# A change to a kernel

A Trainium2 kernel in raw Bass. Each change is traced through the code before it is run; then its result is given, and at the end why.

## The inputs

The reference program's inputs, by name, type and shape:

~~~text
x: float32 [4096, 128]
adj: float32 [4096, 4096]
L0_gnn_kernel: float32 [128, 128]
L0_gnn_bias: float32 [128]
L0_gnn_beta: float32 [4096]
L1_gnn_H_v: float32 [128, 1]
L2_gnn_W: float32 [128, 256]
L2_gnn_b: float32 [128]
L3_gnn_Wq: float32 [128, 128]
L3_gnn_bq: float32 [128]
L3_gnn_Wk: float32 [128, 128]
L3_gnn_bk: float32 [128]
L3_gnn_Wv: float32 [128, 128]
L3_gnn_bv: float32 [128]
L3_gnn_Ws: float32 [128, 128]
L3_gnn_bs: float32 [128]
L3_gnn_Wb: float32 [384, 1]
~~~

## The kernel

This version passes the check below. Parts that the changes do not touch are left out, as marked.

~~~python
from contextlib import ExitStack
import numpy as np
import concourse.bass as bass
from concourse import mybir
F32 = mybir.dt.float32
BF16 = mybir.dt.bfloat16
I32 = mybir.dt.int32
ALU = mybir.AluOpType
ACT = mybir.ActivationFunctionType
AX = mybir.AxisListType
P = 128
N = 4096
T = N // P
# ... lines 14 to 18 left out
H = 4
C = P // H
NC = N // P
QC = 4
# ... lines 23 to 28 stand in the diff
SCALE = float(np.float32(1.0) / np.float32(np.sqrt(C)))
def build(nc, x, adj_rows, k0, b0, beta, hv, w2, b2, wq, bq, wkvs, bkvs, wb, out, h1_table, h2_table, kv_table, adj_table):
    ctx = ExitStack()
    with ctx:
        def sb(name, shape, dt=F32):
            return ctx.enter_context(nc.sbuf_tensor(name, shape, dt))
        def sem(name):
            return ctx.enter_context(nc.semaphore(name))
        x_sb = sb("x_sb", [P, T, P])
# ... lines 38 to 42 left out
        ident = sb("ident", [P, P])
# ... lines 44 to 46 left out
        w2_sb = sb("w2_sb", [P, 2, P])
# ... lines 48 to 54 left out
        wb_bc = sb("wb_bc", [P, 3 * P])
        hv_bc = sb("hv_bc", [P, P])
        hmask = sb("hmask", [P, H])
        h_t = sb("h_t", [P, 2, P + 1])
# ... lines 59 to 61 left out
        work = sb("work", [P, 31240])
# ... lines 63 to 71 left out
        seen = sb("seen", [P, TB, T])
# ... lines 73 to 79 stand in the diff
        chunk = sb("chunk", [P, TB, T], BF16)
        more = sb("more", [P, TB, NP])
        ends4 = sb("ends4", [P, TB])
        last_end = sb("last_end", [P, 1])
# ... lines 84 to 90 stand in the diff
        qval = sb("qval", [P, 4, 3])
        qdiag = sb("qdiag", [P, 3, P])
        quad_col = sb("quad_col", [P, 3 * P], I32)
# ... lines 94 to 101 left out
        upd = work[:, 22528:23040].rearrange("p (t f) -> p t f", t=TB)
        upd2 = work[:, 23040:23552].rearrange("p (t f) -> p t f", t=TB)
        inv = work[:, 23552:23556]
# ... lines 105 to 144 stand in the diff
        link_q = sem("link_q")
# ... lines 146 to 148 left out
        bounds_ready = sem("bounds_ready")
# ... lines 150 to 152 left out
        qv_ready = sem("qv_ready")
# ... lines 154 to 162 stand in the diff
        lgT_ready = sem("lgT_ready")
        lg_done = sem("lg_done")
        mx_ready = {k: sem(f"mx_ready{k}") for k in (1, 3)}
        e_ready = {k: sem(f"e_ready{k}") for k in (1, 3)}
        al_ready = {k: sem(f"al_ready{k}") for k in (1, 3)}
# ... lines 168 to 170 left out
        pv_done = {k: sem(f"pv_done{k}") for k in (1, 2, 3)}
        pv_read = {k: sem(f"pv_read{k}") for k in (1, 2, 3)}
        w_done = sem("w_done")
# ... lines 174 to 184 left out
        z_ready = sem("z_ready")
# ... lines 186 to 201 stand in the diff
        slot_summed = [sem(f"slot_summed{q}") for q in range(NQ)]
# ... lines 203 to 220 left out
        def wait(eng, s, value):
            if isinstance(value, int) and value <= 0:
                return
            eng.wait_ge(s, value)
        def settle(eng):
            eng.nop(nofuse=True)
        def each_tile(eng, body, n=T):
            body(0, 0)
            body(1, 1)
# ... lines 230 to 240 stand in the diff
            def __init__(self, dve, s, per, turn=0):
                self.dve, self.s, self.per, self.base, self.n = dve, s, per, per * turn, 0
            def __call__(self, ins):
                self.n += 1
                assert self.n <= self.per
                ins.then_inc(self.s, 1)
                self.dve.wait_ge(self.s, self.base + self.n)
                settle(self.dve)
            def end(self):
                assert self.n == self.per, self.n
        @block.sync
        def _(sp):
            sp.dma_start(x_sb[:, :, :], x.rearrange("(t p) f -> p t f", p=P)).then_inc(ld, 16)
# ... lines 254 to 271 left out
            with sp.Fori(1, NB) as nb:
                for q in range(NQ):
                    sp.wait_ge(slot_used[q] if q < NQ - 1 else agg_done, nb)
                    sp.wait_ge(slot_summed[q], nb)
                    sp.dma_start(ring[:, q, :, :], block_rows(nb, q)).then_inc(slot_full[q], 16)
            sp.wait_ge(cst, 7)
            for table, width in ((h1_table, P + 1), (h2_table, P), (kv_table, 2 * P)):
                for lo in range(0, width, P):
                    hi = min(width, lo + P)
                    sp.dma_start(table[N:N + 1, lo:hi], zeros[0:1, 0:hi - lo]).then_inc(pads, 16)
            def store_rows(k):
# ... lines 283 to 285 left out
                with sp.Fori(0, T // 2) as i:
                    for b in range(2):
                        sp.wait_ge(ready, 2 * i + b + 1)
                        sp.dma_start(table[bass.ds((2 * i + b) * P, P), :], row[:, b, :]).then_inc(row_stored[k][b], 16)
            def adj_read(eng, k, q):
# ... lines 291 to 304 stand in the diff
            load_adj(1)
# ... lines 306 to 309 left out
            with sp.Fori(0, 4) as i:
                sp.wait_ge(state_reset[3], 8 * i + 10)
                sp.dma_start(out[bass.ds(i * (N // 4), N // 4), :].rearrange("(t p) f -> p t f", p=P),
                             x_sb[:, bass.ds(8 * i, 8), :]).then_inc(fin_out, 16)
            sp.wait_ge(fin_out, 64)
        @block.gpsimd
        def _(pool):
            for s in primed:
                pool.sem_inc(s, 1)
            nc.gpsimd.iota(iota_s[:, :, :], [[1, P], [0, T]], 0, 0, True).then_inc(iotas, 1)
            nc.gpsimd.iota(iota_c[:, :, :], [[1, NC], [0, T]], 0, 0, True).then_inc(iotas, 1)
            nc.gpsimd.iota(iota_m[:, :], [[1, T]], 0, 0, True).then_inc(iotas, 1)
            nc.gpsimd.iota(iota_p[:, :], [[1, 1]], 0, 1, True).then_inc(iotas, 1)
# ... lines 323 to 332 stand in the diff
            nc.gpsimd.memset(ident[:, :], 0.0).then_inc(cst, 1)
# ... lines 334 to 339 left out
            nc.gpsimd.affine_select(out=hmask[:, :], in_=hmask[:, :], compare_op=ALU.is_ge, fill=0.0,
                                    base=0, pattern=[[-C, H]], channel_multiplier=1).then_inc(cst, 1)
            pool.wait_ge(cst, 6)
            nc.gpsimd.affine_select(out=hmask[:, :], in_=hmask[:, :], compare_op=ALU.is_ge, fill=0.0,
                                    base=C - 1, pattern=[[C, H]], channel_multiplier=-1).then_inc(cst, 1)
            nc.gpsimd.memset(node_idx[:, T, :], N).then_inc(padded, 1)
            nc.gpsimd.memset(adj_idx[:, T, :], ZERO_ROW).then_inc(padded, 1)
# ... lines 347 to 353 stand in the diff
                    nc.gpsimd.tensor_copy(stage[:, 0, :], adj_idx[:, bass.ds(t, 1), bass.ds(QC * j, QC)]
# ... lines 355 to 357 left out
                    for c in range(QC):
                        nc.gpsimd.indirect_dma_start(
                            out=ag[:, c, :], out_offset=None, in_=adj_rows,
                            in_offset=bass.IndirectOffsetOnAxis(ap=stage[:, 0, c:c + 1], axis=0)).then_inc(ag_full, 16)
# ... lines 362 to 372 left out
            pool.wait_ge(bounds_ready, 2)
            gather_adj(T)
# ... lines 375 to 381 stand in the diff
                    pool.wait_ge(staged[k], q + 1)
                    settle(pool)
                    for c in range(QC):
# ... lines 385 to 399 stand in the diff
        @block.scalar
        def _(act):
            def normalise(k):
# ... lines 403 to 405 left out
                def relu(t, b):
                    if k in (0, 2, 3):
                        wait(act, tr_done[k], t - 1)
# ... lines 409 to 414 left out
                    nc.scalar.activation(h_t[:, b, 0:P], x_sb[:, t, :], ACT.Relu, bias=nmean[:, bass.ds(t, 1)],
                                         scale=rstd[:, bass.ds(t, 1)]).then_inc(ht_ready[k], 1)
# ... lines 417 to 420 left out
            with act.Fori(0, NB) as nb:
                act.wait_ge(agg_done, nb + 1)
# ... lines 423 to 456 stand in the diff
                    nc.scalar.activation(eT[:, c, :, :], ps[:, 5, :].rearrange("p (h n) -> p h n", h=H),
                                         ACT.Copy).then_inc(eT_out[3], 1)
                act.wait_ge(pv_done[3], q + 3)
                act.wait_ge(o_done, q + 1)
# ... lines 461 to 475 stand in the diff
                ins.then_inc(stat_done[k], 1)
            def moments(k, count):
                if count is not None:
                    dve.wait_ge(stat_done[k], count)
# ... lines 480 to 495 left out
            def node_terms(k):
                def tile(t, b):
                    dve.wait_ge(ht_ready[k], t + 1)
                    if k == 0:
# ... lines 500 to 506 stand in the diff
                    dve.wait_ge(tr_done[k], t + 1)
                    wait(dve, proj_done[k], t - 1)
                    nc.vector.tensor_copy(hT[:, b, :], ps[:, b, 0:P]).then_inc(hT_ready[k], 1)
                    dve.wait_ge(proj_done[k], t + 1)
# ... lines 511 to 563 left out
            def lists(nb, j):
# ... lines 565 to 573 left out
                link(nc.vector.scalar_tensor_tensor(idxf[:, 1, :], got[:, 0, :], float(TB), idxf[:, 1, :], ALU.mult, ALU.add))
                nc.vector.tensor_tensor(node_idx[:, n, :], idxf[:, 0, :], got[:, 1, :], ALU.add)
                nc.vector.scalar_tensor_tensor(adj_idx[:, n, :], got[:, 1, :], float(T * TB), idxf[:, 1, :], ALU.mult,
# ... lines 577 to 583 stand in the diff
                link(nc.vector.tensor_tensor(qcmp[:, :, :], ends_in, nums, ALU.is_le))
                link(nc.vector.tensor_reduce(tile, qcmp[:, :, :], AX.X, ALU.add))
# ... lines 586 to 596 left out
                for n, (v, table) in enumerate(((col, quad_col), (tile, quad_tile), (last, quad_last))):
                    if n:
                        dve.wait_ge(qv_done, n)
                    for c in range(3):
                        ins = nc.vector.tensor_scalar(qdiag[:, c, :], ident[:, :], v[:, c:c + 1], None, ALU.mult)
# ... lines 602 to 610 stand in the diff
                if q == 0:
# ... lines 612 to 651 left out
            nc.vector.memset(bounds[:, 0:1], 0.0).then_inc(bounds_ready, 1)
            dve.wait_ge(bounds_ready, 1)
# ... lines 654 to 661 left out
            lists(NB - 1, 1)
# ... lines 663 to 669 stand in the diff
            number_quads()
            old, best, total, want = sm[:, 0:1], sm[:, 1:2], sm[:, 2:3], sm[:, 3:4]
            def reset(k, turn):
                m, tot = (sm[:, 0:1], sm[:, 2:3]) if k == 1 else (sm[:, 0:4], sm[:, 8:12])
                nc.vector.memset(acc, 0.0)
                nc.vector.memset(tot, 0.0)
# ... lines 676 to 687 stand in the diff
                for c in range(QC):
# ... lines 689 to 742 stand in the diff
                dve.wait_ge(pv_read[2], q + 3)
                settle(dve)
                with dve.If(quad_value(dve, quad_last, q, 1) == 1):
                    t = quad_value(dve, quad_tile, q, T - 1)
                    link = Link(dve, link_e[2], 2, t)
                    dve.wait_ge(w_done, t + 1)
                    nc.vector.tensor_copy(aggS, acc).then_inc(agg_ready, 1)
# ... lines 750 to 772 stand in the diff
                nc.vector.tensor_tensor(qz[:, b, :, :], qT[:, bass.ds(t * P, P)].rearrange("p (a n) -> p a n", a=1)
                                        .to_broadcast([P, H, P]), hmask[:, :].rearrange("p (h a) -> p h a", a=1)
                                        .to_broadcast([P, H, P]), ALU.mult).then_inc(qz_ready, 1)
                dve.wait_ge(agT_done, q + 2)
                dve.wait_ge(s_read, H * q + 1)
                nc.vector.tensor_scalar(neg, ps[:, 1, :], 0.0, NEG, ALU.is_equal, ALU.mult).then_inc(neg_ready, 1)
                dve.wait_ge(neg_ready, q + 2)
                if not isinstance(q, int):
                    dve.wait_ge(eT_done[3], QC * q - QC + 1)
                for h in range(H):
                    dve.wait_ge(s_done, H * q + h + 2)
                    settle(dve)
# ... lines 785 to 791 stand in the diff
                link(nc.vector.tensor_tensor(best3, old3, want3[:, b, :], ALU.max))
                nc.vector.tensor_scalar(nbest[:, b, :], best3, -SCALE, None, ALU.mult)
                link(nc.vector.tensor_tensor(grown[:, b, :], old3, best3, ALU.subtract))
# ... lines 795 to 801 stand in the diff
                    dve.wait_ge(pv_done[3], q + 2)
                    nc.vector.tensor_copy(eT[:, c, :, :], ps[:, 6, :].rearrange("p (h n) -> p h n", h=H)).then_inc(eT_outd, 1)
                dve.wait_ge(al_ready[3], q + 2)
                dve.wait_ge(e_ready[3], H * q + H + 2)
                link(nc.vector.tensor_tensor(total3, total3, alpha[:, b, :], ALU.mult))
                link(nc.vector.tensor_tensor(total3, total3, part[:, b, :], ALU.add))
                heads = acc.rearrange("p (h c) -> p h c", h=H)
                link(nc.vector.tensor_tensor(heads, heads, per_head(alpha[:, b, :]), ALU.mult))
                link.end()
                dve.wait_ge(o_done, q + 2)
                nc.vector.tensor_tensor(acc, acc, ps[:, 7, P:2 * P], ALU.add).then_inc(pv_read[3], 1)
                dve.wait_ge(pv_read[3], q + 3)
                settle(dve)
            def finish3(t):
# ... lines 816 to 819 left out
                link(nc.vector.tensor_copy(fin, xr[:, t, :]))
                link(nc.vector.tensor_tensor(o.rearrange("p (c h) -> p h c", h=H), acc.rearrange("p (h c) -> p h c", h=H),
# ... lines 822 to 828 stand in the diff
                        link(ins)
                ins.then_inc(z_ready, 1)
# ... lines 831 to 855 stand in the diff
# ... lines 856 to 860 left out
                    wait(pe, hT_ready[k], t - 1)
                    nc.tensor.transpose(ps[:, b, 0:P], h_t[:, b, 0:P], ident[:, :]).then_inc(tr_done[k], 1)
                    pe.wait_ge(hT_ready[k], t + 1)
# ... lines 864 to 924 left out
            mm(ps[:, 6, 0:P], zeros[:, :], ident[:, :], start=False, stop=True).then_inc(mean_done, 1)
            for n in range(3):
                pe.wait_ge(qv_ready, n + 1)
                if n:
                    pe.wait_ge(link_q, 12 + n)
# ... lines 930 to 983 stand in the diff
                ins.then_inc(agT_done, 1)
                pe.wait_ge(kT_out, q + 2)
                pe.wait_ge(qz_ready, q + 2)
# ... lines 987 to 994 stand in the diff
                    pe.wait_ge(eT_outd if c % 2 else eT_out[3], 2 * q + c // 2 + 1)
                    for h in range(H):
                        ins = nc.tensor.transpose(ps[:, 5 + c % 2, h * P:(h + 1) * P], e[:, b, h, c * P:(c + 1) * P],
                                                  ident[:, :])
                    ins.then_inc(eT_done[3], 1)
                pe.wait_ge(pv_read[3], q + 2)
                for h in range(H):
                    for c in range(QC):
                        if h == 0:
                            pe.wait_ge(eT_outd if c % 2 else eT_out[3], 2 * q + c // 2 + 2)
                        ins = mm(ps[C * h:C * h + C, 7, 0:P], kvg[:, b, c, P + C * h:P + C * h + C], eT[:, c, h, :],
                                 start=(c == 0), stop=(c == QC - 1))
# ... lines 1007 to 1014 stand in the diff
# ... lines 1015 to 1028 left out
    out = nc.dram_tensor("out_x", (N, P), F32, kind="ExternalOutput").ap()
# ... lines 1030 to 1036 stand in the diff
    return r.results[0]["out_x"]
~~~

## The check

Each version is built for the chip and then run in the instruction-level simulator with its race detector on. The run must end, and the outputs must be finite and agree with the reference within bounds. A version can fail by a data race, a semaphore race, a deadlock, NaN or inf, wrong values, a read of memory that it has not written, or a refusal by the build. The simulator fills memory that was never written with NaN and refuses most reads of bytes that still belong to an earlier tile. The race detector takes semaphore waits and drains, with what follows from them, as order. Queue order serves between TensorE's matmuls and transposes, except in the row-tile case below; on another engine it does not order a compute instruction's write after an earlier compute instruction's read, whatever the distance. It also counts as data races, when nothing orders them, two engines on one PSUM bank and 32-partition quadrant, reads included; two matmuls from different row tiles of one tiling mode into one bank and quadrant; and two Pool instructions in which different Q7 cores both read or both write the same 16 partitions, the cores being counted from each operand's start partition. A wait on an engine's compute instruction covers its earlier compute instructions. Most reads of SBUF or PSUM bytes last written under another tensor's name are refused, padding included.

## Change 1, to the kernel above

~~~diff
--- before.py
+++ after.py
@@ -23,6 +23,9 @@
 QW = QC * P
 NP = N // QW
 QUADS = T * NP
+NBUF = 3
+STEPS = -(-QUADS // NBUF)
+BEHIND = NBUF + 1
 ZERO_ROW = NB * P * T * TB
 EPS = 1e-5
 NEG = -1e30
@@ -73,7 +76,7 @@
         flag = sb("flag", [P, TB, T], BF16)
         pos = sb("pos", [P, TB, T])
         run = sb("run", [P, TB, T])
-        stage = sb("stage", [P, 2, QC], I32)
+        stage = sb("stage", [P, NBUF, QC], I32)
         posi = sb("posi", [P, TB, T], I32)
         sloti = sb("sloti", [P, TB, T], I32)
         slot = sb("slot", [P, TB, T], BF16)
@@ -84,7 +87,9 @@
         quads = sb("quads", [P, TB])
         ends = sb("ends", [P, T + 1])
         bounds = sb("bounds", [P, T + 2], I32)
-        halves = sb("halves", [P, 2], I32)
+        step_at = sb("step_at", [P, STEPS])
+        steps = sb("steps", [P, 1])
+        stepsi = sb("stepsi", [P, 1], I32)
         qnum = sb("qnum", [P, 3])
         qnum1 = sb("qnum1", [P, 3])
         qcmp = sb("qcmp", [P, 3, T])
@@ -105,40 +110,30 @@
         ag = work[:, 30728:31240].rearrange("p (c n) -> p c n", c=QC)
         onehot = work[:, 23560:27656].bitcast(BF16).rearrange("p (b s m) -> p b s m", b=2, s=P)
         coded = work[:, 27656:30728].bitcast(BF16).rearrange("p (b v c m) -> p b v c m", b=2, v=3, c=NC)
-        ac = work[:, 0:1024].rearrange("p (b c n) -> p b c n", b=2, c=QC)
-        hg = work[:, 1024:3088].rearrange("p (b c f) -> p b c f", b=2, c=QC, f=258)
-        hg1 = work[:, 1024:2056].rearrange("p (b c f) -> p b c f", b=2, c=QC)
-        hg2 = work[:, 1024:2048].rearrange("p (b c f) -> p b c f", b=2, c=QC)
-        kvg = work[:, 1024:3072].rearrange("p (b c f) -> p b c f", b=2, c=QC)
-        neg = work[:, 3088:3600]
-        lgT = work[:, 3600:4624].rearrange("p (b c n) -> p b c n", b=2, c=QC)
-        e = work[:, 4624:8720].rearrange("p (b h m) -> p b h m", b=2, h=H)
-        eT = work[:, 8720:10768].rearrange("p (c h n) -> p c h n", c=QC, h=H)
-        kT = work[:, 10768:11280]
-        qz = work[:, 11280:12304].rearrange("p (b h n) -> p b h n", b=2, h=H)
-        acc = work[:, 12304:12432]
-        outT = work[:, 12432:12560]
-        o = work[:, 12560:12688]
-        dif = work[:, 12688:12816]
-        junk = work[:, 12816:13328]
-        fin = work[:, 13328:13456]
-        hmean = work[:, 13456:13584]
-        sm = work[:, 13584:13712]
-        aggS = work[:, 13712:13840]
-        kvrow = work[:, 13840:14352].rearrange("p (b f) -> p b f", b=2)
+        ac = work[:, 0:1536].rearrange("p (b c n) -> p b c n", b=NBUF, c=QC)
+        hg1 = work[:, 1536:3084].rearrange("p (b c f) -> p b c f", b=NBUF, c=QC)
+        hg2 = work[:, 1536:3072].rearrange("p (b c f) -> p b c f", b=NBUF, c=QC)
+        kvg = work[:, 1536:4608].rearrange("p (b c f) -> p b c f", b=NBUF, c=QC)
+        neg = work[:, 4608:5120]
+        lgT = work[:, 5120:6656].rearrange("p (b c n) -> p b c n", b=NBUF, c=QC)
+        e = work[:, 6656:12800].rearrange("p (b h m) -> p b h m", b=NBUF, h=H)
+        eT = work[:, 12800:14848].rearrange("p (c h n) -> p c h n", c=QC, h=H)
+        kT = work[:, 14848:15360]
+        acc, outT, o, dif, fin, hmean, sm, aggS = (work[:, 15360 + P * n:15360 + P * n + P] for n in range(8))
+        qz = work[:, 16384:17920].rearrange("p (b h n) -> p b h n", b=NBUF, h=H)
+        junk = work[:, 24576:24704]
+        kvrow = work[:, 24704:25216].rearrange("p (b f) -> p b f", b=2)
         qT = work[:, 20480:24576]
         xr = h_sb
         ps = ctx.enter_context(nc.psum_tensor("ps", [P, 8, 512], F32))
         ld = sem("ld")
         iotas = sem("iotas")
-        seen_done = sem("seen_done")
         flag_ready = sem("flag_ready")
         place_done = sem("place_done")
         place_read = sem("place_read")
         coded_ready = sem("coded_ready")
         list_done = sem("list_done")
         list_read = sem("list_read")
-        lists_ready = sem("lists_ready")
         link_i = sem("link_i")
         link_t = sem("link_t")
         link_l = sem("link_l")
@@ -154,9 +149,9 @@
         qv_done = sem("qv_done")
         tables_ready = sem("tables_ready")
         row_stored = {k: [sem(f"row_stored{k}_{b}") for b in range(2)] for k in (1, 2, 3)}
-        ac_full = {k: [sem(f"ac_full{k}_{b}") for b in range(2)] for k in (1, 2, 3)}
-        hg_full = {k: [sem(f"hg_full{k}_{b}") for b in range(2)] for k in (1, 2, 3)}
-        link_a = {k: sem(f"link_a{k}") for k in (1, 2, 3)}
+        ac_full = {k: [sem(f"ac_full{k}_{b}") for b in range(NBUF)] for k in (1, 2, 3)}
+        hg_full = {k: [sem(f"hg_full{k}_{b}") for b in range(NBUF)] for k in (1, 2, 3)}
+        link_a = sem("link_a")
         link_e = {k: sem(f"link_e{k}") for k in (1, 2, 3)}
         state_reset = {k: sem(f"state_reset{k}") for k in (1, 2, 3)}
         mean_done = sem("mean_done")
@@ -186,16 +181,15 @@
         ez_ready = sem("ez_ready")
         fin_out = sem("fin_out")
         cst = sem("cst")
-        chain = sem("chain")
         block = ctx.enter_context(nc.Block())
-        stat_done = [sem(f"stat_done{k}") for k in range(4)]
+        stat_done = [sem(f"stat_done{k}") for k in range(2)]
         ln_ready = [sem(f"ln_ready{k}") for k in range(4)]
         var_ready = [sem(f"var_ready{k}") for k in range(4)]
         std_ready = [sem(f"std_ready{k}") for k in range(4)]
         ht_ready = [sem(f"ht_ready{k}") for k in range(4)]
-        tr_done = [sem(f"tr_done{k}") for k in range(4)]
-        hT_ready = [sem(f"hT_ready{k}") for k in range(4)]
-        proj_done = [sem(f"proj_done{k}") for k in range(4)]
+        tr_done = {k: sem(f"tr_done{k}") for k in (0, 2, 3)}
+        hT_ready = {k: sem(f"hT_ready{k}") for k in (0, 2, 3)}
+        proj_done = {k: sem(f"proj_done{k}") for k in (0, 2, 3)}
         post_done = [sem(f"post_done{k}") for k in range(4)]
         slot_full = [sem(f"slot_full{q}") for q in range(NQ)]
         slot_used = [sem(f"slot_used{q}") for q in range(NQ)]
@@ -230,11 +224,21 @@
             with eng.Fori(1, n // 2) as i:
                 body(2 * i, 0)
                 body(2 * i + 1, 1)
-        def two_by_two(eng, body):
-            steps = eng.value_load(halves[0:1, 0:1], min_val=1, max_val=QUADS // 2)
-            with eng.Fori(0, steps) as i:
-                body(2 * i, 0)
-                body(2 * i + 1, 1)
+        class Quad:
+            def __init__(self, turn, b):
+                self.turn, self.b, self.q = turn + b // NBUF, b % NBUF, NBUF * turn + b
+            def ahead(self, n):
+                turn = self.turn + (self.b + n) // NBUF if (self.b + n) // NBUF else self.turn
+                return Quad(turn, (self.b + n) % NBUF)
+        def each_quad(eng, body):
+            last = eng.value_load(stepsi[0:1, 0:1], min_val=1, max_val=STEPS)
+            with eng.Fori(0, last) as i:
+                for b in range(NBUF):
+                    body(Quad(i, b))
+        def adj_loaded(eng, k, g):
+            eng.wait_ge(ac_full[k][g.b], 16 * (g.turn + 1))
+        def nodes_gathered(eng, k, g):
+            eng.wait_ge(hg_full[k][g.b], 16 * QC * (g.turn + 1))
         def quad_value(eng, table, q, most):
             return eng.value_load(table[0:1, bass.ds(q, 1)], min_val=0, max_val=most)
         class Link:
@@ -291,14 +295,16 @@
                 s, n = {1: (lgT_ready, 1), 2: (pv_done[2], 2), 3: (agT_done, 1)}[k]
                 eng.wait_ge(s, q + n)
             def load_adj(k):
-                def load(q, b):
+                def load(g):
+                    q, b = g.q, g.b
                     sp.dma_start(ac[:, b, :, :], adj_table[bass.ds(q * P, P), :]
                                  .rearrange("p (c n) -> p c n", c=QC)).then_inc(ac_full[k][b], 16)
-                def step(q, b):
-                    adj_read(sp, k, q)
-                    load(q + 1, 1 - b)
-                load(0, 0)
-                two_by_two(sp, step)
+                def step(g):
+                    adj_read(sp, k, g.q)
+                    load(g.ahead(NBUF - 1))
+                for b in range(NBUF - 1):
+                    load(Quad(0, b))
+                each_quad(sp, step)
             store_rows(1)
             sp.wait_ge(tables_ready, 1)
             sp.wait_ge(ag_all, 1)
@@ -323,10 +329,11 @@
             nc.gpsimd.iota(iota_j[:, :, :], [[0, TB], [QW, NP]], 0, 0, True).then_inc(iotas, 1)
             nc.gpsimd.iota(row0[:, :], [[P * T * TB, NB], [1, TB]], -ZERO_ROW, 0, True).then_inc(iotas, 1)
             nc.gpsimd.iota(qnum[:, :], [[P, 3]], 0, 1, True).then_inc(iotas, 1)
+            nc.gpsimd.iota(step_at[:, :], [[NBUF, STEPS]], 0, 0, True).then_inc(iotas, 1)
             nc.gpsimd.memset(ones_b[:, :], 1.0).then_inc(iotas, 1)
             nc.gpsimd.memset(tri[:, :], 1.0).then_inc(iotas, 1)
             nc.gpsimd.memset(gate[:, :, :], 1.0).then_inc(iotas, 1)
-            pool.wait_ge(iotas, 10)
+            pool.wait_ge(iotas, 11)
             nc.gpsimd.memset(gate[:, :, 0:1], 0.0).then_inc(iotas, 1)
             nc.gpsimd.affine_select(out=tri[:, :], in_=tri[:, :], compare_op=ALU.is_gt, fill=0.0,
                                     base=0, pattern=[[1, P]], channel_multiplier=-1).then_inc(iotas, 1)
@@ -347,7 +354,7 @@
             pool.wait_ge(padded, 2)
             def gather_adj(t):
                 first = pool.value_load(bounds[0:1, bass.ds(t, 1)], min_val=0, max_val=QUADS)
-                end = pool.value_load(bounds[0:1, bass.ds(t + 1, 1)], min_val=1, max_val=QUADS + 2)
+                end = pool.value_load(bounds[0:1, bass.ds(t + 1, 1)], min_val=1, max_val=QUADS + BEHIND)
                 with pool.Fori(first, end) as q:
                     j = nc.s_assert_within(q - first, 0, NP - 1,
                                            skip_runtime_bounds_check_because="a tile has at most N neighbours")
@@ -375,7 +382,8 @@
             pool.sem_inc(ag_all, 1)
             def gather_nodes(k):
                 rows, table = {1: (hg1, h1_table), 2: (hg2, h2_table), 3: (kvg, kv_table)}[k]
-                def gather(q, b):
+                def gather(g):
+                    q, b = g.q, g.b
                     column = quad_value(pool, quad_col, q, T * NC)
                     nc.gpsimd.tensor_copy(stage[:, b, :], node_idx[:, :, :].rearrange("p t c -> p (t c)")[:, bass.ds(column, QC)]
                                           ).then_inc(staged[k], 1)
@@ -385,15 +393,16 @@
                         nc.gpsimd.indirect_dma_start(
                             out=rows[:, b, c, :], out_offset=None, in_=table,
                             in_offset=bass.IndirectOffsetOnAxis(ap=stage[:, b, c:c + 1], axis=0)).then_inc(hg_full[k][b], 16)
-                def step(q, b):
-                    pool.wait_ge(pv_done[k], q + 2)
+                def step(g):
+                    pool.wait_ge(pv_done[k], g.q + 2)
                     settle(pool)
-                    gather(q + 1, 1 - b)
+                    gather(g.ahead(NBUF - 1))
                 pool.wait_ge(tables_ready, 1)
                 for b in range(2):
                     pool.wait_ge(row_stored[k][b], 16 * (T // 2))
-                gather(0, 0)
-                two_by_two(pool, step)
+                for b in range(NBUF - 1):
+                    gather(Quad(0, b))
+                each_quad(pool, step)
             pool.wait_ge(pads, 16 * 5)
             for k in (1, 2, 3):
                 gather_nodes(k)
@@ -423,34 +432,37 @@
                 act.wait_ge(up_done, 1 + nb)
                 nc.scalar.activation(aggT[:, :], ps[:, 0, :], ACT.Copy).then_inc(agg_out, 1)
             normalise(1)
-            def exps1(q, b):
+            def exps1(g):
+                q, b = g.q, g.b
                 act.wait_ge(mx_ready[1], q + 2)
                 act.wait_ge(eT_done[1], q + 1)
                 act.wait_ge(pv_read[1], q + 1)
-                nc.scalar.activation(sm[:, 10 + b:11 + b], sm[:, 6 + b:7 + b], ACT.Exp).then_inc(al_ready[1], 1)
+                nc.scalar.activation(sm[:, 12 + b:13 + b], sm[:, 4 + b:5 + b], ACT.Exp).then_inc(al_ready[1], 1)
                 nc.scalar.activation(e[:, b, 0, :], ps[:, b, :], ACT.Exp, bias=sm[:, 8 + b:9 + b],
-                                     accum_out=sm[:, 12 + b:13 + b]).then_inc(e_ready[1], 1)
+                                     accum_out=sm[:, 16 + b:17 + b]).then_inc(e_ready[1], 1)
                 act.wait_ge(eT_done[1], q + 2)
                 act.wait_ge(pv_done[1], q + 2)
-                nc.scalar.activation(eT[:, :, 0, :], ps[:, 2, :].rearrange("p (c n) -> p c n", c=QC),
+                nc.scalar.activation(eT[:, :, 0, :], ps[:, 3, :].rearrange("p (c n) -> p c n", c=QC),
                                      ACT.Copy).then_inc(eT_out[1], 1)
             use_exp()
             act.wait_ge(tables_ready, 1)
-            two_by_two(act, exps1)
+            each_quad(act, exps1)
             normalise(2)
             normalise(3)
-            def keys(q, b):
+            def keys(g):
+                q, b = g.q, g.b
                 act.wait_ge(kT_done, q + 2)
                 act.wait_ge(s_done, H * q + 1)
                 nc.scalar.activation(kT[:, :], ps[:, 0, :], ACT.Copy).then_inc(kT_out, 1)
-            def step3(q, b):
-                keys(q + 1, 1 - b)
+            def step3(g):
+                q, b = g.q, g.b
+                keys(g.ahead(1))
                 act.wait_ge(mx_ready[3], q + 2)
                 act.wait_ge(pv_read[3], q + 1)
-                nc.scalar.activation(sm[:, 28 + 4 * b:32 + 4 * b], sm[:, 12 + 4 * b:16 + 4 * b], ACT.Exp, scale=SCALE).then_inc(al_ready[3], 1)
+                nc.scalar.activation(sm[:, 36 + 4 * b:40 + 4 * b], sm[:, 12 + 4 * b:16 + 4 * b], ACT.Exp, scale=SCALE).then_inc(al_ready[3], 1)
                 for h in range(H):
-                    nc.scalar.activation(e[:, b, h, :], e[:, b, h, :], ACT.Exp, bias=sm[:, 20 + 4 * b + h:21 + 4 * b + h],
-                                         scale=SCALE, accum_out=sm[:, 36 + 4 * b + h:37 + 4 * b + h]).then_inc(e_ready[3], 1)
+                    nc.scalar.activation(e[:, b, h, :], e[:, b, h, :], ACT.Exp, bias=sm[:, 24 + 4 * b + h:25 + 4 * b + h],
+                                         scale=SCALE, accum_out=sm[:, 48 + 4 * b + h:49 + 4 * b + h]).then_inc(e_ready[3], 1)
                 for c in (0, 2):
                     act.wait_ge(eT_done[3], QC * q + c + 2)
                     act.wait_ge(pv_done[3], q + 2)
@@ -461,15 +473,15 @@
                 nc.scalar.activation(outT[:, :], ps[:, 7, 0:P], ACT.Copy).then_inc(oT_out, 1)
                 with act.If(quad_value(act, quad_last, q, 1) == 1):
                     act.wait_ge(z_ready, quad_value(act, quad_tile, q, T - 1) + 1)
-                    nc.scalar.activation(sm[:, 55:56], sm[:, 54:55], ACT.Exp, scale=-1.0).then_inc(ez_ready, 1)
+                    nc.scalar.activation(sm[:, 75:76], sm[:, 74:75], ACT.Exp, scale=-1.0).then_inc(ez_ready, 1)
             use_exp()
-            keys(0, 0)
-            two_by_two(act, step3)
+            keys(Quad(0, 0))
+            each_quad(act, step3)
         @block.vector
         def _(dve):
             dve.wait_ge(ld, 16 * NLD)
             dve.wait_ge(cst, 7)
-            dve.wait_ge(iotas, 12)
+            dve.wait_ge(iotas, 13)
             def row_stats(k, nb):
                 for j in range(TB):
                     ins = nc.vector.bn_stats(stats[:, TB * nb + j, :], x_sb[:, TB * nb + j, :])
@@ -500,7 +512,7 @@
                         nc.vector.tensor_copy(h_sb[:, t, :], h_t[:, b, 0:P]).then_inc(ht_copied, 1)
                     if k == 1:
                         wait(dve, post_done[1], t)
-                        nc.vector.tensor_tensor_reduce(out=junk[:, 0:P], in0=h_t[:, b, 0:P], in1=hv_bc[:, :], scale=1.0,
+                        nc.vector.tensor_tensor_reduce(out=junk, in0=h_t[:, b, 0:P], in1=hv_bc[:, :], scale=1.0,
                                                        scalar=0.0, op0=ALU.mult, op1=ALU.add,
                                                        accum_out=h_t[:, b, P:P + 1]).then_inc(post_done[1], 1)
                         return
@@ -577,7 +589,7 @@
                                                ALU.add).then_inc(list_read, 1)
                 link.end()
             def number_quads():
-                link = Link(dve, link_q, 16)
+                link = Link(dve, link_q, 17)
                 ends_in = ends[:, 1:T + 1].rearrange("p (a t) -> p a t", a=1).to_broadcast([P, 3, T])
                 nums = qnum[:, :].rearrange("p (c a) -> p c a", a=1).to_broadcast([P, 3, T])
                 tile, begin, col, last = (qval[:, n, :] for n in range(4))
@@ -602,9 +614,10 @@
                     ins.then_inc(qv_ready, 1)
                     dve.wait_ge(qv_done, n + 1)
                     link(nc.vector.tensor_copy(table[:, :], ps[:, 1, 0:3 * P]))
-                link(nc.vector.tensor_scalar(halves[:, 1:2], ends[:, T:T + 1], 1.0, None, ALU.add))
+                link(nc.vector.tensor_scalar(step_at[:, :], step_at[:, :], ends[:, T:T + 1], None, ALU.is_lt))
+                link(nc.vector.tensor_reduce(steps[:, :], step_at[:, :], AX.X, ALU.add))
                 link.end()
-                nc.vector.tensor_scalar(halves[:, 0:1], halves[:, 1:2], 1, None, ALU.logical_shift_right).then_inc(tables_ready, 1)
+                nc.vector.tensor_copy(stepsi[:, :], steps[:, :]).then_inc(tables_ready, 1)
                 dve.wait_ge(tables_ready, 1)
             def reduce_slot(nb, q):
                 dve.wait_ge(slot_full[q], 16 * nb + 16 if not isinstance(nb, int) else 16 * (nb + 1))
@@ -663,7 +676,7 @@
             code(NB - 1, 3)
             lists(NB - 1, 2)
             lists(NB - 1, 3)
-            nc.vector.tensor_scalar(bounds[:, T + 1:T + 2], ends[:, T:T + 1], 2.0, None, ALU.add).then_inc(bounds_ready, 1)
+            nc.vector.tensor_scalar(bounds[:, T + 1:T + 2], ends[:, T:T + 1], float(BEHIND), None, ALU.add).then_inc(bounds_ready, 1)
             dve.wait_ge(bounds_ready, 2)
             moments(1, NB)
             node_terms(1)
@@ -676,12 +689,13 @@
                 nc.vector.memset(m, -3.0e38).then_inc(state_reset[k], 1)
                 dve.wait_ge(state_reset[k], turn + 2)
                 settle(dve)
-            def logits(q, b):
-                dve.wait_ge(ac_full[1][b], 8 * (q - b) + 16)
-                dve.wait_ge(hg_full[1][b], 32 * (q - b) + 64)
+            def logits(g):
+                q, b = g.q, g.b
+                adj_loaded(dve, 1, g)
+                nodes_gathered(dve, 1, g)
                 dve.wait_ge(lgT_ready, q + 1)
                 wait(dve, lg_done, q)
-                link = Link(dve, link_a[1], 1, q)
+                link = Link(dve, link_a, 1, q)
                 link(nc.vector.tensor_scalar(neg, ac[:, b, :, :].rearrange("p c n -> p (c n)"), 0.0, NEG,
                                              ALU.is_equal, ALU.mult))
                 link.end()
@@ -689,54 +703,58 @@
                     ins = nc.vector.scalar_tensor_tensor(lgT[:, b, c, :], ac[:, b, c, :], hg1[:, b, c, P:P + 1],
                                                          neg[:, c * P:(c + 1) * P], ALU.mult, ALU.add)
                 ins.then_inc(lgT_ready, 1)
-            def maxima(q, b):
+            def maxima(g):
+                q, b = g.q, g.b
                 dve.wait_ge(lg_done, q + 2)
                 dve.wait_ge(al_ready[1], q + 1)
                 link = Link(dve, link_m[1], 3, q)
                 link(nc.vector.tensor_reduce(want, ps[:, b, :], AX.X, ALU.max))
                 link(nc.vector.tensor_tensor(best, old, want, ALU.max))
                 nc.vector.tensor_scalar(sm[:, 8 + b:9 + b], best, -1.0, None, ALU.mult)
-                link(nc.vector.tensor_tensor(sm[:, 6 + b:7 + b], old, best, ALU.subtract))
+                link(nc.vector.tensor_tensor(sm[:, 4 + b:5 + b], old, best, ALU.subtract))
                 link.end()
                 nc.vector.tensor_copy(old, best).then_inc(mx_ready[1], 1)
                 dve.wait_ge(mx_ready[1], q + 2)
-            def add_up(q, b):
+            def add_up(g):
+                q, b = g.q, g.b
                 dve.wait_ge(al_ready[1], q + 2)
                 dve.wait_ge(e_ready[1], q + 3)
-                nc.vector.scalar_tensor_tensor(total, total, sm[:, 10 + b:11 + b], sm[:, 12 + b:13 + b], ALU.mult, ALU.add)
+                nc.vector.scalar_tensor_tensor(total, total, sm[:, 12 + b:13 + b], sm[:, 16 + b:17 + b], ALU.mult, ALU.add)
                 dve.wait_ge(pv_done[1], q + 3)
-                nc.vector.scalar_tensor_tensor(acc, acc, sm[:, 10 + b:11 + b], ps[:, 4 + b, 0:P], ALU.mult,
+                nc.vector.scalar_tensor_tensor(acc, acc, sm[:, 12 + b:13 + b], ps[:, 4 + b, 0:P], ALU.mult,
                                                ALU.add).then_inc(pv_read[1], 1)
                 dve.wait_ge(pv_read[1], q + 3)
                 settle(dve)
             def finish1(t):
                 link = Link(dve, link_e[1], 7, t)
-                link(nc.vector.reciprocal(sm[:, 14:15], total))
-                link(nc.vector.tensor_scalar(sm[:, 15:16], old, 0.5 * NEG, None, ALU.is_gt))
-                link(nc.vector.tensor_tensor(sm[:, 14:15], sm[:, 14:15], sm[:, 15:16], ALU.mult))
-                link(nc.vector.tensor_scalar(sm[:, 16:17], sm[:, 15:16], -1.0, 1.0, ALU.mult, ALU.add))
-                link(nc.vector.scalar_tensor_tensor(fin, acc, sm[:, 14:15], x_sb[:, t, :], ALU.mult, ALU.add))
-                link(nc.vector.scalar_tensor_tensor(o, hmean, sm[:, 16:17], fin, ALU.mult, ALU.add))
+                link(nc.vector.reciprocal(sm[:, 20:21], total))
+                link(nc.vector.tensor_scalar(sm[:, 21:22], old, 0.5 * NEG, None, ALU.is_gt))
+                link(nc.vector.tensor_tensor(sm[:, 20:21], sm[:, 20:21], sm[:, 21:22], ALU.mult))
+                link(nc.vector.tensor_scalar(sm[:, 22:23], sm[:, 21:22], -1.0, 1.0, ALU.mult, ALU.add))
+                link(nc.vector.scalar_tensor_tensor(fin, acc, sm[:, 20:21], x_sb[:, t, :], ALU.mult, ALU.add))
+                link(nc.vector.scalar_tensor_tensor(o, hmean, sm[:, 22:23], fin, ALU.mult, ALU.add))
                 nc.vector.bn_stats(stats[:, t, :], o)
                 link(nc.vector.tensor_copy(x_sb[:, t, :], o))
                 link.end()
                 reset(1, t + 1)
-            def step1(q, b):
-                logits(q + 1, 1 - b)
-                maxima(q, b)
-                add_up(q, b)
+            def step1(g):
+                q, b = g.q, g.b
+                logits(g.ahead(1))
+                maxima(g)
+                add_up(g)
                 with dve.If(quad_value(dve, quad_last, q, 1) == 1):
                     finish1(quad_value(dve, quad_tile, q, T - 1))
             dve.wait_ge(mean_done, T + 1)
             nc.vector.tensor_scalar(hmean, ps[:, 6, 0:P], 1.0 / N, None, ALU.mult).then_inc(post_done[1], 1)
             dve.wait_ge(post_done[1], T + 1)
             reset(1, 0)
-            logits(0, 0)
-            two_by_two(dve, step1)
+            logits(Quad(0, 0))
+            each_quad(dve, step1)
             dve.wait_ge(state_reset[1], T + 2)
             moments(2, None)
             node_terms(2)
-            def step2(q, b):
+            def step2(g):
+                q, b = g.q, g.b
                 dve.wait_ge(pv_done[2], q + 3)
                 dve.wait_ge(state_reset[2], quad_value(dve, quad_tile, q, T - 1) + 2)
                 nc.vector.tensor_tensor(acc, acc, ps[:, b, 0:P], ALU.add).then_inc(pv_read[2], 1)
@@ -750,23 +768,24 @@
                     dve.wait_ge(agg_ready, t + 2)
                     nc.vector.memset(acc, 0.0).then_inc(state_reset[2], 1)
                     dve.wait_ge(w_done, t + 2)
-                    link(nc.vector.tensor_tensor(fin, ps[:, 2, 0:P], selfterm[:, t, :], ALU.add))
+                    link(nc.vector.tensor_tensor(fin, ps[:, 3, 0:P], selfterm[:, t, :], ALU.add))
                     link(nc.vector.scalar_tensor_tensor(o, fin, 0.0, x_sb[:, t, :], ALU.max, ALU.add))
                     nc.vector.bn_stats(stats[:, t, :], o)
                     link.end()
                     nc.vector.tensor_copy(x_sb[:, t, :], o).then_inc(w_read, 1)
             nc.vector.memset(acc, 0.0).then_inc(state_reset[2], 1)
-            two_by_two(dve, step2)
+            each_quad(dve, step2)
             dve.wait_ge(w_read, T + 1)
             moments(3, None)
             node_terms(3)
             old3, best3, total3 = sm[:, 0:4], sm[:, 4:8], sm[:, 8:12]
-            grown, nbest, alpha, part, want3 = (sm[:, 12 + 8 * n:20 + 8 * n].rearrange("p (b h) -> p b h", b=2)
+            grown, nbest, alpha, part, want3 = (sm[:, 12 + 12 * n:24 + 12 * n].rearrange("p (b h) -> p b h", b=NBUF)
                                                 for n in range(5))
-            z = [sm[:, 52:53], sm[:, 53:54], sm[:, 54:55]]
-            ez, nb_, some, rl = sm[:, 55:56], sm[:, 56:57], sm[:, 60:64], sm[:, 64:68]
+            z = [sm[:, 72:73], sm[:, 73:74], sm[:, 74:75]]
+            ez, nb_, some, rl = sm[:, 75:76], sm[:, 76:77], sm[:, 80:84], sm[:, 84:88]
             per_head = (lambda v: v.rearrange("p (h a) -> p h a", a=1).to_broadcast([P, H, C]))
-            def scores(q, b):
+            def scores(g):
+                q, b = g.q, g.b
                 t = 0 if isinstance(q, int) else quad_value(dve, quad_tile, q, T - 1)
                 if not isinstance(q, int):
                     dve.wait_ge(s_done, H * q - H + 1)
@@ -785,7 +804,8 @@
                     nc.vector.tensor_tensor_reduce(out=e[:, b, h, :], in0=ps[:, 2 + h % 3, :], in1=neg, scale=1.0,
                                                    scalar=-3.0e38, op0=ALU.add, op1=ALU.max,
                                                    accum_out=want3[:, b, h:h + 1]).then_inc(s_read, 1)
-            def maxima3(q, b):
+            def maxima3(g):
+                q, b = g.q, g.b
                 dve.wait_ge(s_read, H * q + H + 1)
                 dve.wait_ge(al_ready[3], q + 1)
                 link = Link(dve, link_m[3], 2, q)
@@ -795,7 +815,8 @@
                 link.end()
                 nc.vector.tensor_copy(old3, best3).then_inc(mx_ready[3], 1)
                 dve.wait_ge(mx_ready[3], q + 2)
-            def add_up3(q, b):
+            def add_up3(g):
+                q, b = g.q, g.b
                 link = Link(dve, link_u, 3, q)
                 for c in (1, 3):
                     dve.wait_ge(eT_done[3], QC * q + c + 2)
@@ -822,7 +843,7 @@
                                              per_head(rl), ALU.mult))
                 link(nc.vector.tensor_tensor(dif, o, fin, ALU.subtract))
                 for n, v in enumerate((o, fin, dif)):
-                    ins = nc.vector.tensor_tensor_reduce(out=junk[:, 0:P], in0=v, in1=wb_bc[:, n * P:(n + 1) * P],
+                    ins = nc.vector.tensor_tensor_reduce(out=junk, in0=v, in1=wb_bc[:, n * P:(n + 1) * P],
                                                          scale=1.0, scalar=z[n - 1] if n else 0.0, op0=ALU.mult,
                                                          op1=ALU.add, accum_out=z[n])
                     if n < 2:
@@ -831,25 +852,26 @@
                 dve.wait_ge(ez_ready, t + 1)
                 link(nc.vector.tensor_scalar(ez, ez, -1.0, -1.0, ALU.mult, ALU.add))
                 link(nc.vector.reciprocal(nb_, ez))
-                link(nc.vector.scalar_tensor_tensor(junk[:, 0:P], dif, nb_, o, ALU.mult, ALU.add))
-                link(nc.vector.tensor_tensor(fin, junk[:, 0:P], x_sb[:, t, :], ALU.add))
+                link(nc.vector.scalar_tensor_tensor(junk, dif, nb_, o, ALU.mult, ALU.add))
+                link(nc.vector.tensor_tensor(fin, junk, x_sb[:, t, :], ALU.add))
                 link(nc.vector.tensor_copy(x_sb[:, t, :], fin))
                 link.end()
                 reset(3, t + 1)
-            def step3(q, b):
-                maxima3(q, b)
-                scores(q + 1, 1 - b)
-                add_up3(q, b)
+            def step3(g):
+                q, b = g.q, g.b
+                maxima3(g)
+                scores(g.ahead(1))
+                add_up3(g)
                 with dve.If(quad_value(dve, quad_last, q, 1) == 1):
                     finish3(quad_value(dve, quad_tile, q, T - 1))
             reset(3, 0)
-            scores(0, 0)
-            two_by_two(dve, step3)
+            scores(Quad(0, 0))
+            each_quad(dve, step3)
         @block.tensor
         def _(pe):
             mm = nc.tensor.matmul
             pe.wait_ge(cst, 7)
-            pe.wait_ge(iotas, 12)
+            pe.wait_ge(iotas, 13)
             pe.wait_ge(ld, 16 * NLD)
             def project(k):
                 def tile(t, b):
@@ -930,54 +952,59 @@
                 mm(ps[:, 1, 0:3 * P], ones[:, :], qdiag[:, :, :].rearrange("p c n -> p (c n)"), start=True,
                    stop=True).then_inc(qv_done, 1)
             pe.wait_ge(tables_ready, 1)
-            def logits(q, b):
+            def logits(g):
+                q, b = g.q, g.b
                 pe.wait_ge(lgT_ready, q + 2)
                 pe.wait_ge(e_ready[1], q + 1)
                 for c in range(QC):
                     ins = nc.tensor.transpose(ps[:, b, c * P:(c + 1) * P], lgT[:, b, c, :], ident[:, :])
                 ins.then_inc(lg_done, 1)
-            def step1(q, b):
-                logits(q + 1, 1 - b)
+            def step1(g):
+                q, b = g.q, g.b
+                logits(g.ahead(1))
                 pe.wait_ge(e_ready[1], q + 3)
                 pe.wait_ge(eT_out[1], q + 1)
                 for c in range(QC):
-                    ins = nc.tensor.transpose(ps[:, 2, c * P:(c + 1) * P], e[:, b, 0, c * P:(c + 1) * P], ident[:, :])
+                    ins = nc.tensor.transpose(ps[:, 3, c * P:(c + 1) * P], e[:, b, 0, c * P:(c + 1) * P], ident[:, :])
                 ins.then_inc(eT_done[1], 1)
                 pe.wait_ge(eT_out[1], q + 2)
                 pe.wait_ge(pv_read[1], q + 1)
-                pe.wait_ge(hg_full[1][b], 32 * (q - b) + 64)
+                nodes_gathered(pe, 1, g)
                 for c in range(QC):
                     ins = mm(ps[:, 4 + b, 0:P], eT[:, c, 0, :], hg1[:, b, c, 0:P], start=(c == 0), stop=(c == QC - 1))
                 ins.then_inc(pv_done[1], 1)
-            logits(0, 0)
-            two_by_two(pe, step1)
+            logits(Quad(0, 0))
+            each_quad(pe, step1)
             project(2)
             pe.wait_ge(post_done[2], T)
-            def neighbours(q, b):
-                pe.wait_ge(ac_full[2][b], 8 * (q - b) + 16)
-                pe.wait_ge(hg_full[2][b], 32 * (q - b) + 64)
+            def neighbours(g):
+                q, b = g.q, g.b
+                adj_loaded(pe, 2, g)
+                nodes_gathered(pe, 2, g)
                 pe.wait_ge(pv_read[2], q + 1)
                 for c in range(QC):
                     ins = mm(ps[:, b, 0:P], hg2[:, b, c, :], ac[:, b, c, :], start=(c == 0), stop=(c == QC - 1))
                 ins.then_inc(pv_done[2], 1)
-            def step2(q, b):
-                neighbours(q + 1, 1 - b)
+            def step2(g):
+                q, b = g.q, g.b
+                neighbours(g.ahead(1))
                 with pe.If(quad_value(pe, quad_last, q, 1) == 1):
                     t = quad_value(pe, quad_tile, q, T - 1)
                     pe.wait_ge(agg_ready, t + 2)
                     pe.wait_ge(w_read, t + 1)
-                    mm(ps[:, 2, 0:P], aggS, w2_sb[:, 1, :], start=True, stop=True).then_inc(w_done, 1)
-            neighbours(0, 0)
-            two_by_two(pe, step2)
+                    mm(ps[:, 3, 0:P], aggS, w2_sb[:, 1, :], start=True, stop=True).then_inc(w_done, 1)
+            neighbours(Quad(0, 0))
+            each_quad(pe, step2)
             project(3)
             pe.wait_ge(post_done[3], T)
-            def scores(q, b):
-                pe.wait_ge(hg_full[3][b], 32 * (q - b) + 64)
+            def scores(g):
+                q, b = g.q, g.b
+                nodes_gathered(pe, 3, g)
                 pe.wait_ge(kT_out, q + 1)
                 for c in range(QC):
                     ins = nc.tensor.transpose(ps[:, 0, c * P:(c + 1) * P], kvg[:, b, c, 0:P], ident[:, :])
                 ins.then_inc(kT_done, 1)
-                pe.wait_ge(ac_full[3][b], 8 * (q - b) + 16)
+                adj_loaded(pe, 3, g)
                 pe.wait_ge(neg_ready, q + 1)
                 for c in range(QC):
                     ins = nc.tensor.transpose(ps[:, 1, c * P:(c + 1) * P], ac[:, b, c, :], ident[:, :])
@@ -987,8 +1014,9 @@
                 for h in range(H):
                     pe.wait_ge(s_read, H * q + max(h - 2, 0) + 1)
                     mm(ps[:, 2 + h % 3, :], qz[:, b, h, :], kT[:, :], start=True, stop=True).then_inc(s_done, 1)
-            def step3(q, b):
-                scores(q + 1, 1 - b)
+            def step3(g):
+                q, b = g.q, g.b
+                scores(g.ahead(1))
                 for c in range(QC):
                     if c == 0:
                         pe.wait_ge(e_ready[3], H * q + H + 2)
@@ -1007,8 +1035,8 @@
                 ins.then_inc(pv_done[3], 1)
                 pe.wait_ge(oT_out, q + 2)
                 nc.tensor.transpose(ps[:, 7, P:2 * P], outT[:, :], ident[:, :]).then_inc(o_done, 1)
-            scores(0, 0)
-            two_by_two(pe, step3)
+            scores(Quad(0, 0))
+            each_quad(pe, step3)
 def kernel(**inputs):
     import concourse.bacc as bacc
     from concourse.bass_utils import run_bass_kernel_spmd
@@ -1030,7 +1058,7 @@
     h1_table, h2_table, kv_table, adj_table = (
         nc.dram_tensor(n, shape, F32, kind="Internal").ap()
         for n, shape in (("h1_table", (N + 1, P + 1)), ("h2_table", (N + 1, P)), ("kv_table", (N + 1, 2 * P)),
-                         ("adj_table", ((QUADS + 2) * P, QW))))
+                         ("adj_table", ((QUADS + BEHIND) * P, QW))))
     build(nc, a["x"], a["adj_rows"], a["k0"], a["b0"], a["beta"], a["hv"], a["w2"], a["b2"],
           a["wq"], a["bq"], (a["wk"], a["wv"], a["ws"]), (a["bk"], a["bv"], a["bs"]), a["wb"], out, h1_table, h2_table, kv_table, adj_table)
     r = run_bass_kernel_spmd(nc, [{"in_" + n: np.ascontiguousarray(v) for n, v in arrays.items()}], core_ids=[0])
~~~

### Trace

1. Hunks in order.
- Constants: `NBUF = 3`, `STEPS`, `BEHIND = 4`.
- `stage` gets 3 slots. `halves` gives way to `step_at`, `steps`, `stepsi`.
- The `work` views are laid out again with three slots for `ac`, `hg1`, `hg2`, `kvg`, `lgT`, `e`, `qz`. `junk` and `kvrow` move.
- Semaphores `seen_done`, `lists_ready`, `chain` go. `stat_done` has 2, the projection dictionaries lose key 1, and `ac_full`/`hg_full` have three per layer.
- `Quad`, `each_quad`, `adj_loaded`, `nodes_gathered` replace `two_by_two`.
- SP adjacency loads and Pool node gathers run two quads ahead.
- One more iota, so the counts become 11 and 13. Table padding becomes `BEHIND`.
- ACT, DVE and PE bodies take `g`. `sm` columns move. PSUM bank 2 becomes 3 for the layer 1 `e` transpose and the layer 2 projection.
- `number_quads` has 17 links. DRAM `adj_table` is longer.

2. Is the trip count right? `step_at` holds 0, 3, ..., 255 (QUADS = 32·8 = 256, STEPS = 86). `is_lt` against n, then the sum, counts j with 3j < n, which is ceil(n/3): n = 1 gives 1, n = 4 gives 2, n = 256 gives 86. The old block had one link for `halves`, the new one has two, hence 17. The reduce is linked before `tensor_copy(stepsi...)`, and `tables_ready` publishes that. The PE waits `link_q` at 12+n come before the extra link. The count holds.

3. Are the iota counts right? There were 10 before `pool.wait_ge(iotas, 10)`, and one is added. The two later increments give 13, which DVE and PE await. `step_at` is therefore written before it is read.

4. Do the padded quads fit? With S steps, 3S ≤ n+2, and the furthest load is 3S-1+2 = 3S+1 ≤ n+3. `bounds` ends at n+4 and `adj_table` has QUADS+4 quads. At n = 256 the index is 259, below the 384 columns of `quad_col`. The lines that clamp the padded columns are left out and are not judged here.

5. Do the `work` views overlap? `ac` 0:1536, gathered rows 1536:4608, `neg` to 5120, `lgT` to 6656, `e` 6656+3·2048 = 12800, `eT` to 14848, `kT` to 15360. Eight 128-column views reach 16384, and `qz` reaches 17920. `qT` is 20480:24576, `junk` 24576:24704, `kvrow` to 25216. `hg1` is 3·516 = 1548, ending at 3084. These ranges are disjoint, with `hg1` inside the gathered rows. `junk` lies over the old `onehot`, but DVE ran `lists(NB - 1, 3)` before `node_terms(1)`. The inner lines of `lists` are partly left out.

6. `sm` in layer 3: grown 12:24, nbest 24:36, alpha 36:48, part 48:60, want 60:72, z 72:75, ez 75, nb 76, some 80:84, rl 84:88. ACT uses `36 + 4 * b`, `24 + 4 * b + h`, `48 + 4 * b + h`, and 74 to 75. These match. In layer 1, `4 + b`, `8 + b`, `12 + b`, `16 + b` and 20 to 22 are distinct.

7. PSUM banks. Layer 1: logits in 0 to 2, `e` transpose in 3 (ACT reads `ps[:, 3, :]`), values in 4 to 6. `hmean` reads bank 6 before DVE's `logits(Quad(0, 0))`, and the PE values follow from that. Layer 2: 0 to 2, with `w` in 3 on both sides. Within these two loops no two of these uses share a bank.

8. Is a slot free when a loop loads it? At step q SP loads q+2 into slot (q+2)%3, which is the slot of q-1. Layer 1 waits `lgT_ready` ≥ q+1. DVE adds one per quad, and PE awaits q'+2 for quad q', so there is one primed count and q+1 means quad q-1 is done. For Pool, `pv_done` ≥ q+2 with two primed means q-1 is done. The first trip (q = 0) loads slot 2, fresh. A middle trip (q = 4) loads 6 into slot 0 after quad 3. Steady state is ordered.

9. What does the last trip leave? Take S steps. Pool's last step is q = 3S-1, and it gathers 3S+1 into slot 1. Who waits for that gather? DVE's layer 1 step calls `logits(g.ahead(1))`, reaching 3S, slot 0, turn S. PE's `nodes_gathered(pe, 1, g)` reaches 3S-1. For slot 1 the highest awaited value is 64·S, at quad 3S-2. The gather of 3S+1 brings `hg_full[1][1]` to 64·(S+1), and no printed wait asks for that. With two buffers the last gather was 2S, and DVE's last `logits` awaited exactly that one.

10. Does anything order it before layer 2? `gather_nodes(2)` waits `tables_ready`, from DVE, and `row_stored[2][b]`, from SP's stores; neither is Pool's gathers. It then runs `gather(Quad(0, 0))` and `gather(Quad(0, 1))`. The second performs `nc.gpsimd.tensor_copy(stage[:, b, :], ...)` with b = 1. The unawaited indirect DMAs read their offsets from `stage[:, 1, c:c + 1]`. That is a write against a DMA read with no semaphore between them.
Its gathers then write `hg2` slot 1, 2048:2560, over `hg1` slot 1, 2052:2568, which the old gathers write. The Trainium skill's DMA page says a later DMA is not ordered behind an earlier one by sharing queue or engine, and only the full completion count is. `settle(pool)` is a nop and does not complete a DMA. `pv_done[1]` covers only matmuls up to 3S-1, which never awaited it.

11. The same on SP: the last load, 3S+1, goes to `ac` slot 1 on `ac_full[1][1]`, and its last count has no waiter. `load_adj(2)` opens by loading slots 0 and 1 again. Lines 306 to 309 are left out, so any wait there is unseen. Step 10 stands on printed Pool lines. Layer 2 into layer 3 repeats it, since `neighbours` also stops at 3S.

12. Weighing: counts, layout and banks agree. The fault present for any n is the prefetch two ahead with consumers only one ahead, across the change of layer. Real time would probably let the old DMAs finish, so values would stay right, but the race detector has no order to accept. The forecast is a data race at the start of the layer 2 gathers, in `stage` slot 1 and the gathered rows, or in `ac` slot 1. The main doubt is a hidden wait or the detector's treatment of DMAs.

Verdict before the run: it fails with a data race (chance of passing: 13 in 100).

### Result

The version failed with a data race.

~~~text
RaceCondition: Single-core race (core 0)
WRITE(stage) without proper synchronization with prior op READ(stage) that updates hg_full1_1 to 1040, but this WRITE only waited on hg_full1_1 >= 1024.
Prior Instruction I-839 :  PL DMACopy out=[dt.float32@work_set+2052:[[31240, 128], [1, 129]]] in=[dt.float32@h1_table_set:[[129, 4097], [1, 129]], dt.int32@stage_set+4:[[12, 128], [1, 1]], R[Pool_last_index_837]] queue=qPoolDynamic mode=Copy oob_is_err=True cce_op=AluOpType.bypass single_packet=False ant_dge_precooked=False  update:S[hg_full1_1]+=16
Current Instruction I-891 :  PL TensorCopy out=[dt.int32@stage_set+4:[[12, 128], [1, 4]]] in=[dt.int32@node_idx_set:R[Pool_tmp_894][[1056, 128], [1, 4]]]  update:S[staged2]++1
~~~

## Trying a fix

Steps 9 and 10 found it: I-839 is the first `hg1` gather of quad 3S+1, raising `hg_full1_1` to 1040 (S = 16); I-891 rewrites `stage` slot 1 after only 1024. Pool must await its final gathers each layer. SP gets the same for step 11's `ac` loads.

~~~diff
--- before.py
+++ after.py
@@ -236,4 +236,5 @@
                 for b in range(NBUF):
                     body(Quad(i, b))
+            return last
         def adj_loaded(eng, k, g):
             eng.wait_ge(ac_full[k][g.b], 16 * (g.turn + 1))
@@ -305,5 +306,7 @@
                 for b in range(NBUF - 1):
                     load(Quad(0, b))
-                each_quad(sp, step)
+                last = each_quad(sp, step)
+                for b in range(NBUF - 1):
+                    adj_loaded(sp, k, Quad(last, b))
             store_rows(1)
             sp.wait_ge(tables_ready, 1)
@@ -403,5 +406,7 @@
                 for b in range(NBUF - 1):
                     gather(Quad(0, b))
-                each_quad(pool, step)
+                last = each_quad(pool, step)
+                for b in range(NBUF - 1):
+                    nodes_gathered(pool, k, Quad(last, b))
             pool.wait_ge(pads, 16 * 5)
             for k in (1, 2, 3):
~~~

Slots 0 and 1 each receive S+1 transfers, so waits for `64 * (S + 1)` and `16 * (S + 1)` are reached without help from another engine and cannot deadlock. They complete every prefetch before its slot, `stage` or overlapping rows are reused. Slot 2 ends at quad 3S-1, which consumers await. The remaining risks are the loop count's register value used after the loop and a fault in the rotated slots that the first race hid; both look small. Chance of passing: 84 in 100.

The patched version passed the check.

The run confirms that the build accepts the loop count after the loop and that no reported race remains; the patched version was not run on a chip. The patch cures the fault. For slot 0 the Pool wait repeats what consumers already awaited. Pool and SP now hold at each layer's end for their own prefetches. That SP lacked such a wait rests on left-out lines 306 to 309, and no run tested its hunk alone.

## Why change 1 failed

The rule is in the message, and the Trainium skill's DMA page agrees that only the full completion count shows that a DMA's data has landed; for the race detector a gather's offsets, too, may be rewritten only once that completion is known. Before the change, layer 1's last gather was the one that DVE's last `logits` awaited, and Pool waited for later work of DVE. For the gathered rows, which the old and the new gathers both write, a chip has no order here either. The long layer change probably hides it, but no run shows that.

The trace in hindsight. The forecast was right. Step 9 decided it with the count for slot 1 that has no waiter, and step 10 named the reported pair. Both hold. Step 11 rested partly on left-out lines after `load_adj(1)`; the message does not settle that adjacency race, and the patched version adds waits for it. Step 4 left the padded column clamps unjudged, and step 5 part of `lists`. Step 12's guess that values would stay right was not run.

To carry over. When a prefetch is deepened across loops that reuse the same slots, compare the last DMA issued per slot with the highest count anyone awaits, and check that the full completion count is awaited before the next loop rewrites the offsets or the buffer.
